# A change to a kernel

A Trainium2 kernel in raw Bass for eight cores. Each change is traced through the code before it is run; then its result is given, and at the end why.

## The inputs

From the reference program:

~~~python
kernel_name = 'mk_cond_seq_d2_seqx_r2_253ef5'
~~~

The reference program's inputs, by name, type and shape, before any split over the cores:

~~~text
x: float32 [4, 1024, 512]
itok_B_34_63: int32 [4]
fside_Bx16xSxS_0: float32 [4, 16, 1024, 1024]
condB_theta: float32 [4]
condB_phi: float32 [4]
mask_Bx1xSxS_bk0: bool [4, 1, 1024, 1024]
L0_cond_W_ada: float32 [512, 1024]
L0_cond_b_ada: float32 [1024]
L0_cond_Wq: float32 [512, 512]
L0_cond_bq: float32 [512]
L0_cond_Wk: float32 [512, 512]
L0_cond_bk: float32 [512]
L0_cond_Wv: float32 [512, 512]
L0_cond_bv: float32 [512]
L0_cond_Wo: float32 [512, 512]
L0_cond_bo: float32 [512]
L0_cond_W1: float32 [512, 2048]
L0_cond_b1: float32 [2048]
L0_cond_W2: float32 [2048, 512]
L0_cond_b2: float32 [512]
L0_cond_g2: float32 [512]
L0_cond_beta2: float32 [512]
~~~

## The kernel

This version passes the check below. Parts that the changes do not touch are left out, as marked.

~~~python
import math
import numpy as np
import concourse.bass as bass
from concourse import mybir
from concourse.alu_op_type import AluOpType as ALU
ACT = mybir.ActivationFunctionType
F32 = mybir.dt.float32
F32R = mybir.dt.float32r
BF16 = mybir.dt.bfloat16
U8 = mybir.dt.uint8
I32 = mybir.dt.int32
CORES = 8
P = 128
B, S, D, H, F = 4, 1024, 512, 16, 2048
SHARE = CORES // B
OWN = S // SHARE
CH = 512
NC = S // CH
DH = D // H
KT = D // P
FT = F // P
GH = P // DH
NG = H // GH
NT = OWN // P
NK = S // P
UNITS = NG * NT
STEPS = UNITS * GH
HALVES = 2 * UNITS
HALF = D // 2
TERMS = 3
RING = 13
PROJ = 1 + NC
# ... lines 33 to 39 left out
GELU = 1.702
LAG = 2
NU = 4
# ... lines 43 to 49 stand in the diff
def wait_if(eng, sem, value):
    if value > 0:
        eng.wait_ge(sem, value)
class Memory:
# ... lines 54 to 59 left out
    def put(self, place, name, shape, dt=F32):
        return self.nc.alloc_sbuf_tensor_at(name, shape, dt, offset=self.base + place)
# ... lines 62 to 64 left out
def build_program(nc, io):
    mem = Memory(nc)
    new, put = mem.new, mem.put
    ident = new("ident", [P, P])
# ... lines 69 to 92 left out
    at_q, at_k = mem.room(8 * KB), [mem.room(8 * KB) for _ in range(2)]
    at_v, at_ring = mem.room(16 * KB), mem.room(RING * 4 * KB)
    at_probT, at_mask, at_c = mem.room(32 * KB), mem.room(8 * KB), mem.room(16 * KB)
# ... lines 96 to 99 left out
    wqk = [put(at_wqk + p * 4 * KB, f"wqk{p}", [P, 2, KT, P], F32R) for p in range(2)]
    wqk_raw = put(at_wraw, "wqk_raw", [P, 2, KT, P])
# ... lines 102 to 107 left out
    xin = [put(at_probT + (16 + 8 * c) * KB, f"xin{c}", [P, NK // 2, D]) for c in range(NC)]
# ... lines 109 to 111 left out
    wv = [put(at_c + p * 8 * KB, f"wv{p}", [P, KT, D], F32R) for p in range(2)]
    bv = put(at_bv, "bv", [P, D])
    wo_raw = put(at_x[1] + 8 * KB, "wo_raw", [P, KT, D])
    wo = [put(a, f"wo{p}", [P, KT, D], F32R) for p, a in enumerate((at_k[0], at_wqk))]
    bo, b2 = (put(at_wraw + i * 2 * KB, n, [P, D]) for i, n in enumerate(("bo", "b2")))
    x2 = put(at_mask, "x2", [P, NT, D])
    hn = put(at_stage, "hn", [P, D])
    hfull = put(at_stage + 2 * KB, "hfull", [P, KT, P])
# ... lines 120 to 129 stand in the diff
    ps_x, ps_ctx = (nc.alloc_psum_tensor(n, [P, CH], F32) for n in ("ps_x", "ps_ctx"))
    ps_o = [ps_x, ps_x, ps_pT[0], ps_x]
    ps_u = [ps_pT[1], ps_ctx, ps_pT[0], ps_x]
    sem = nc.alloc_semaphore
    cond_loaded, bv_loaded, wv_loaded, mask_loaded = (sem(n) for n in ("cond_loaded", "bv_loaded", "wv_loaded", "mask_loaded"))
    ada_loaded = [sem(f"ada_loaded{kt}") for kt in range(KT)]
    x_loaded = [sem(f"x_loaded{i}") for i in range(NK // 2)]
    wqk_loaded, wo_loaded, rows_loaded = (sem(n) for n in ("wqk_loaded", "wo_loaded", "rows_loaded"))
    bias_loaded = [sem(f"bias_loaded{r}") for r in range(RING)]
    w_loaded = [sem(f"w_loaded{r}") for r in range(WRING)]
    out_stored = sem("out_stored")
    ident_step, cond_step, ang_ready, sin_done, cexp_done, silu_done = (sem(n) for n in (
        "ident_step", "cond_step", "ang_ready", "sin_done", "cexp_done", "silu_done"))
    eps_set, mom_done, std_done, nmr_done, ln_step, xn_own, xn_other = (sem(n) for n in (
        "eps_set", "mom_done", "std_done", "nmr_done", "ln_step", "xn_own", "xn_other"))
    ada_mm, ada_copied, ada_turned, ada_done, bqs_done = (sem(n) for n in ("ada_mm", "ada_copied", "ada_turned", "ada_done", "bqs_done"))
    xT_ready, xfull_done, x_hi, x_lo = (sem(n) for n in ("xT_ready", "xfull_done", "x_hi", "x_lo"))
    wv_hi, wv_lo, v_mm, v_done = (sem(n) for n in ("wv_hi", "wv_lo", "v_mm", "v_done"))
    wq_hi, wk_hi, wq_lo, wk_lo = (sem(n) for n in ("wq_hi", "wk_hi", "wq_lo", "wk_lo"))
    proj_mm, proj_hi, proj_lo = (sem(n) for n in ("proj_mm", "proj_hi", "proj_lo"))
    mask_done, mask_added, qk_done, half_done, max_done, exp_done = (sem(n) for n in (
        "mask_done", "mask_added", "qk_done", "half_done", "max_done", "exp_done"))
    pT_ready = sem("pT_ready")
    pT_out = [sem(f"pT_out{h}") for h in range(2)]
    rinv_done, rb_turned, rbT_out, pv_done, cn_done, c_hi, c_lo, poison_done = (sem(n) for n in (
        "rinv_done", "rb_turned", "rbT_out", "pv_done", "cn_done", "c_hi", "c_lo", "poison_done"))
    wo_hi, wo_lo, o_mm, x2_done, ln2_step, mom2_done, std2_done, hn_done = (sem(n) for n in (
        "wo_hi", "wo_lo", "o_mm", "x2_done", "ln2_step", "mom2_done", "std2_done", "hn_done"))
    hT_ready, h_aff, h_late, h_hi, h_lo = (sem(n) for n in ("hT_ready", "h_aff", "h_late", "h_hi", "h_lo"))
    w_hi, w_lo, u_mm, sig_done, u_done, u_hi, u_lo = (sem(n) for n in ("w_hi", "w_lo", "u_mm", "sig_done", "u_done", "u_hi", "u_lo"))
    b1s_done, nsin_done, x2b_done, y_mm, y_done, cos_done, rot_done, out_done = (sem(n) for n in (
        "b1s_done", "nsin_done", "x2b_done", "y_mm", "y_done", "cos_done", "rot_done", "out_done"))
# ... lines 162 to 168 stand in the diff
    for a, first in ((2, 7), (3, 15)):
# ... lines 170 to 184 stand in the diff
    def bias_of(n):
        a, i = divmod(n, PROJ)
        return bqs[:, a:a + 1] if i == 0 else bk[:, a:a + 1]
    def proj_bank(n):
        return early_bank[("proj", n)][:] if n < PROJ else ps_x[:]
    def turned_unit(g):
        w = g // 2 - 1
        return w if 0 <= w < UNITS else None
# ... lines 193 to 198 left out
    C_LAG = 6
    AHEAD = WRING - LAG + 1
    ROTATE_AT = range(4, 4 + 2 * NT, 2)
    EARLY_T = 2
    block = nc.Block()
    with block:
        @block.sync
        def _(sp):
            def load_x(i):
                c, r = divmod(i, NK // 4)
                sp.dma_start(xin[c][:, 2 * r:2 * r + 2, :], io["x"][:, 2 * i:2 * i + 2, :]).then_inc(x_loaded[i], 16)
            def load_wqk(a):
                if a:
                    sp.wait_ge(wq_lo, a)
                    sp.wait_ge(wk_lo, a)
                sp.dma_start(wqk_raw[:], io["wqk"][a]).then_inc(wqk_loaded, 16)
            def load_bias(s):
                un, j = divmod(s, GH)
                a, t = divmod(un, NT)
                if s >= RING:
                    sp.wait_ge(pT_ready, 2 * (s - RING + 1))
                sp.dma_start(row[s % RING][:], io["bias"][a * GH + j, t * P:(t + 1) * P, :]).then_inc(bias_loaded[s % RING], 16)
            def load_w(f):
                r = f % WRING
                if f >= WRING:
                    sp.wait_ge(w_lo, f - WRING + 1)
# ... lines 225 to 231 stand in the diff
            load_x(0)
            load_x(1)
            for kt in range(KT):
                sp.dma_start(ada[:, kt], io["W_ada"][kt * P:(kt + 1) * P, :]).then_inc(ada_loaded[kt], 16)
# ... lines 236 to 238 left out
            sp.dma_start(wv_raw[:], io["Wv"]).then_inc(wv_loaded, 16)
            sp.dma_start(mask8[:], io["mask"]).then_inc(mask_loaded, 16)
            sp.dma_start(bv[:], io["bv"].partition_broadcast(P)).then_inc(bv_loaded, 16)
# ... lines 242 to 244 left out
            for s in range(GH, RING):
                load_bias(s)
            for g in range(HALVES):
                w = turned_unit(g)
                if w is not None:
                    for s in range(GH * w + 2 * (g % 2), GH * w + 2 * (g % 2) + 2):
                        if s + RING < STEPS:
# ... lines 252 to 263 stand in the diff
                load_w(f)
            for t in range(NT):
                sp.wait_ge(out_done, t + 1)
                sp.dma_start(io["out"][t * P:(t + 1) * P, :], out_sb[:, t, :]).then_inc(out_stored, 16)
            sp.wait_ge(out_stored, 16 * NT)
        @block.gpsimd
        def _(pool):
            pool.memset(ident[:], 0.0).then_inc(ident_step, 1)
            pool.wait_ge(ident_step, 1)
            pool.affine_select(out=ident[:], in_=ident[:], compare_op=ALU.not_equal, fill=1.0, base=0,
                               pattern=[[-1, P]], channel_multiplier=1).then_inc(ident_step, 1)
            pool.wait_ge(ident_step, 2)
            pool.tensor_copy(identr[:], ident[:]).then_inc(ident_step, 1)
# ... lines 277 to 282 stand in the diff
                cols = slice(t * P, (t + 1) * P)
                pool.tensor_tensor(ctx[1][:, a, cols], cn[:, w % NCN, :], ctx[0][:, a, cols].bitcast(F32), ALU.subtract).then_inc(c_lo, 1)
            def low_w(f):
                r = f % WRING
                pool.wait_ge(w_hi, f + 1)
                pool.tensor_tensor(w_part[r][1][:], w_raw[r][:], w_part[r][0][:].bitcast(F32), ALU.subtract).then_inc(w_lo, 1)
            for kt in range(KT):
                pool.wait_ge(wv_hi, kt + 1)
                pool.tensor_tensor(wv[1][:, kt], wv_raw[:, kt], wv[0][:, kt].bitcast(F32), ALU.subtract).then_inc(wv_lo, 1)
            for s in range(STEPS):
                un, j = divmod(s, GH)
                if j == 0 and un < NT:
                    pool.wait_ge(mask_done, un + 1)
                pool.wait_ge(bias_loaded[s % RING], 16 * (s // RING + 1))
                pool.tensor_tensor(row[s % RING][:], row[s % RING][:], maskneg[:, un % NT, :], ALU.add).then_inc(mask_added, 1)
# ... lines 298 to 314 stand in the diff
                pool.tensor_tensor(x2[:, t, :], x2[:, t, :], b2[:], ALU.add).then_inc(x2b_done, 1)
        @block.tensor
        def _(pe):
            def project(n, lo, hi):
                a, i = divmod(n, PROJ)
                c = max(i - 1, 0)
                if lo == 0:
                    pe.wait_ge(wk_lo if i else wq_lo, a + 1)
# ... lines 323 to 328 left out
                if hi == len(todo):
                    mm.then_inc(proj_mm, 1)
            def values_of(i):
                c, r = divmod(i, NK // 2)
                for kt in range(KT):
                    if i == 0:
                        pe.wait_ge(wv_lo, kt + 1)
                    for x, y in SPLIT:
# ... lines 337 to 350 stand in the diff
                a, t = divmod(un, NT)
                if g % (2 * NT) == 0:
                    pe.wait_ge(proj_lo, PROJ * (a + 1))
# ... lines 354 to 363 left out
            def turn(s):
                pe.wait_ge(exp_done, s + 1)
                for half in range(2):
                    wait_if(pe, pT_out[half], s)
                    for m in range(NK // 2):
                        kt = half * (NK // 2) + m
                        tr = pe.transpose(ps_pT[half][:, m * P:(m + 1) * P], row[s % RING][:, kt * P:(kt + 1) * P], ident[:])
                    tr.then_inc(pT_ready, 1)
            def turn_rb(w):
# ... lines 373 to 376 left out
                for j in range(GH):
                    tr = pe.matmul(ps_ctx[j * DH:(j + 1) * DH, P:2 * P], rinv[:, w % 2, j:j + 1].to_broadcast([P, DH]), ident[:], start=True, stop=True)
                    tr.then_inc(rb_turned, 1)
            def context(w, tiles):
# ... lines 381 to 392 left out
                if NK - 1 in tiles:
                    mm.then_inc(pv_done, 1)
            def output(t):
                if t == 0:
                    pe.wait_ge(proj_lo, PROJ * NG)
                elif t == 2:
                    for half in range(2):
                        pe.wait_ge(pT_out[half], STEPS)
                else:
                    pe.wait_ge(x2_done, t - (t > 2))
                for kt in range(KT):
# ... lines 404 to 410 stand in the diff
                        mm = pe.matmul(ps_o[t][:], ctx[x][:, kt, t * P:(t + 1) * P], wo[y][:, kt, :], start=False,
                                       stop=(kt == KT - 1 and x == 1), skip_group_check=True)
                mm.then_inc(o_mm, 1)
            def turn_h(t):
                pe.wait_ge(hn_done, t + 1)
                pe.wait_ge(max_done, STEPS)
                for kt in range(KT):
                    tr = pe.transpose(ps_s[t][:, kt * P:(kt + 1) * P], hn[:, kt * P:(kt + 1) * P], ident[:])
                tr.then_inc(hT_ready, 1)
            def keep_warm(n):
                for _ in range(n):
                    pe.transpose(ps_pT[0][:, 0:P], ident[:], ident[:])
            pe.wait_ge(ident_step, 3)
            keep_warm(WARM_X)
# ... lines 425 to 441 stand in the diff
            project(1, 0, PROJ_MM)
            pe.wait_ge(proj_lo, 1)
# ... lines 444 to 456 stand in the diff
                if g < HALVES:
                    scores(g)
                for i in V_AT.get(g, ()):
# ... lines 460 to 466 stand in the diff
                if w1 is not None:
                    turn(GH * w1 + 2 * half)
                if w2 is not None:
                    context(w2, range(half * NK // 2, (half + 1) * NK // 2))
                if w1 is not None:
                    turn(GH * w1 + 2 * half + 1)
                if g in PROJ_AT:
                    n, lo, hi = PROJ_AT[g]
                    if lo == 0:
                        if n == PROJ:
                            pe.wait_ge(v_done, NK)
                        pe.wait_ge(proj_lo, n)
# ... lines 479 to 484 stand in the diff
                    pe.wait_ge(w_lo, f + 1)
                    wait_if(pe, u_done, f - len(ps_u) + 1)
                if lo == 0 and f < len(ps_u):
                    pe.wait_ge(*((pT_out[1], STEPS), (cn_done, UNITS), (x2_done, NT - 1), (x2_done, NT))[f])
                pe.wait_ge(h_lo, hi)
                for kt in range(KT):
                    for x, y in SPLIT:
                        mm = pe.matmul(ps_u[f % len(ps_u)][:, cols], w_part[r][x][:, 0, kt * P:(kt + 1) * P], hT[y][:, kt, cols],
                                       start=(kt == 0 and x + y == 0), stop=(kt == KT - 1 and x == 1))
                if hi == NT:
                    mm.then_inc(u_mm, 1)
            def second(f, t):
                if t == 0:
                    pe.wait_ge(u_lo, f + 1)
                for x, y in SPLIT:
# ... lines 500 to 527 stand in the diff
            eng.wait_ge(pT_ready, 2 * s + half + 1)
            wait_if(eng, pv_done, un - 1)
            do(probT[un % 2][:, j, half * (NK // 2):(half + 1) * (NK // 2), :],
               ps_pT[half][:].rearrange("p (m q) -> p m q", q=P)).then_inc(pT_out[half], 1)
        @block.vector
        def _(dve):
# ... lines 534 to 575 left out
            def normalise_x(i):
# ... lines 577 to 579 left out
                if c:
                    for k in range(2):
                        m = 2 * i + k
                        dve.scalar_tensor_tensor(out=nmr[:, m:m + 1], in0=mom[:, m, 0:1], scalar=-1.0, in1=rstd[:, m:m + 1],
                                                 op0=ALU.mult, op1=ALU.mult).then_inc(nmr_done, 1)
                    return
                for k in range(2):
                    m = 2 * i + k
                    dve.tensor_scalar(xin[c][:, 2 * r + k, :], xin[c][:, 2 * r + k, :], mom[:, m, 0:1], rstd[:, m:m + 1],
                                      ALU.subtract, ALU.mult).then_inc(xn_own, 1)
            def parts_own(kt):
                dve.wait_ge(xfull_done, kt + 1)
                dve.tensor_copy(xT[0][0][:, kt, :], xfull[kt % 2][:]).then_inc(x_hi, 1)
                dve.wait_ge(x_hi, kt + 1)
                dve.tensor_tensor(xT[0][1][:, kt, :], xfull[kt % 2][:], xT[0][0][:, kt, :].bitcast(F32), ALU.subtract).then_inc(x_lo, 1)
            def low_other(kt):
                dve.wait_ge(x_hi, KT + kt + 1)
                dve.tensor_tensor(xT[1][1][:, kt, :], ps_s[kt][:], xT[1][0][:, kt, :].bitcast(F32), ALU.subtract).then_inc(x_lo, 1)
            def low_wq(a):
                dve.wait_ge(wq_hi, a + 1)
                dve.scalar_tensor_tensor(out=wqk[1][:, 0].rearrange("p k n -> p (k n)"), in0=wqk_raw[:, 0].rearrange("p k n -> p (k n)"), scalar=SC,
                                         in1=wqk[0][:, 0].rearrange("p k n -> p (k n)").bitcast(F32),
                                         op0=ALU.mult, op1=ALU.subtract).then_inc(wq_lo, 1)
            def low_wk(a):
                dve.wait_ge(wk_hi, a + 1)
                dve.tensor_tensor(wqk[1][:, 1], wqk_raw[:, 1], wqk[0][:, 1].bitcast(F32), ALU.subtract).then_inc(wk_lo, 1)
            def low_w(f):
                r = f % WRING
                dve.wait_ge(w_hi, f + 1)
                dve.tensor_tensor(w_part[r][1][:], w_raw[r][:], w_part[r][0][:].bitcast(F32), ALU.subtract).then_inc(w_lo, 1)
            def low_proj(n):
                dve.wait_ge(proj_hi, n + 1)
                dve.scalar_tensor_tensor(out=part_of(n, 1), in0=proj_bank(n), scalar=bias_of(n), in1=part_of(n, 0).bitcast(F32),
                                         op0=ALU.add, op1=ALU.subtract).then_inc(proj_lo, 1)
            def add_bv(i):
                dve.wait_ge(v_mm, i + 1)
                if i == 0:
                    dve.wait_ge(bv_loaded, 16)
                dve.tensor_tensor(vst[:, i, :], early_bank[("v", i)][:], bv[:], ALU.add).then_inc(v_done, 1)
# ... lines 619 to 652 left out
            add_bv(0)
            low_other(0)
            add_bv(1)
            for kt in range(1, KT):
                low_other(kt)
# ... lines 658 to 665 stand in the diff
                keys = slice(half * CH, (half + 1) * CH)
                dve.wait_ge(qk_done, g + 1)
                if half == 0:
                    dve.wait_ge(mask_added, s + 1)
                    dve.tensor_tensor_reduce(row[s % RING][:, keys], ps_s[j][:], row[s % RING][:, keys], -1.0, 3.0e38, ALU.add,
# ... lines 671 to 679 left out
            def finish_context(w):
                dve.wait_ge(pv_done, w + 1)
                dve.wait_ge(rbT_out, w + 1)
                wait_if(dve, c_lo, w - NCN + 1)
                dve.tensor_tensor(cn[:, w % NCN, :], ps_ctx[:, 0:P], rbT[:], ALU.mult).then_inc(cn_done, 1)
            def out_of(s, half):
                if not on_act(s, half):
                    copy_out(dve, dve.tensor_copy, s, half)
# ... lines 688 to 692 left out
            def residual(t):
                dve.wait_ge(o_mm, t + 1)
                dve.wait_ge(rows_loaded, 16 * 2)
                dve.wait_ge(mask_added, STEPS)
                if t == 0:
                    first_head = negmax[:, 0:GH * NT].rearrange("p (t j) -> p t j", j=GH)[:, :, 0]
                    dve.tensor_scalar(poison[:], first_head, -MASKED, 0.0, ALU.mult, ALU.mult).then_inc(poison_done, 1)
                    dve.wait_ge(poison_done, 1)
                dve.scalar_tensor_tensor(out=x2[:, t, :], in0=ps_o[t][:], scalar=poison[:, t:t + 1], in1=bo[:], op0=ALU.add, op1=ALU.add
                                         ).then_inc(x2_done, 1)
                dve.wait_ge(x2_done, t + 1)
                ln2_link(dve.bn_stats(stats2[:, t, :], x2[:, t, :]))
                dve.bn_aggr(mom2[:, t, :], stats2[:, t, :]).then_inc(mom2_done, 1)
            def normalise_h(t):
                dve.wait_ge(std2_done, t + 1)
                ln2_link(dve.reciprocal(rstd2[:, t:t + 1], rstd2[:, t:t + 1]))
                wait_if(dve, hT_ready, t)
                dve.tensor_scalar(hn[:], x2[:, t, :], mom2[:, t, 0:1], rstd2[:, t:t + 1], ALU.subtract, ALU.mult).then_inc(hn_done, 1)
            def low_h(t):
# ... lines 712 to 720 stand in the diff
                    dve.tensor_scalar(hfull[:, kt, :], ps_s[t][:, kt * P:(kt + 1) * P], g2[:, kt:kt + 1], beta2[:, kt:kt + 1],
                                      ALU.mult, ALU.add).then_inc(h_late, 1)
# ... lines 723 to 730 stand in the diff
                softmax_in(g, 1)
                if w1 is not None:
                    out_of(GH * w1 + 2 * half, 1)
                    if half == 1:
                        inverse(w1)
# ... lines 736 to 770 stand in the diff
            def add_sine(t, yv, ov, m, e):
                sn = (trig[:, 0, 2 + m:3 + m], nsin[:, m:m + 1])[e]
                return dve.scalar_tensor_tensor(out=ov[:, :, m, e], in0=yv[:, :, m, 1 - e], scalar=sn,
                                                in1=ov[:, :, m, e], op0=ALU.mult, op1=ALU.add)
# ... lines 775 to 782 left out
            for f in range(FT):
# ... lines 784 to 787 left out
                dve.scalar_tensor_tensor(out=uf[f % 2][:], in0=ps_u[f % len(ps_u)][:], scalar=b1[:, f:f + 1], in1=sig[f % 2][:],
                                         op0=ALU.add, op1=ALU.mult).then_inc(u_done, 1)
                dve.wait_ge(u_hi, f + 1)
                dve.tensor_tensor(u[f % NU][1][:], uf[f % 2][:], u[f % NU][0][:].bitcast(F32), ALU.subtract).then_inc(u_lo, 1)
                if WRING <= f + AHEAD < FT:
# ... lines 793 to 799 stand in the diff
                    dve.scalar_tensor_tensor(out=ov[:, :, m, :], in0=yv[:, :, m, :], scalar=trig[:, 1, 2 + m:3 + m],
                                             in1=ov[:, :, m, :], op0=ALU.mult, op1=ALU.add).then_inc(y_done, 1)
# ... lines 802 to 806 left out
            for t in range(NT):
                finish(t)
        @block.scalar
        def _(act):
            def root_x(i):
                act.wait_ge(mom_done, i + 1)
                act.activation(rstd[:, 2 * i:2 * i + 2], mom[:, 2 * i:2 * i + 2, 1], ACT.Sqrt, bias=eps[:, 0:1]).then_inc(std_done, 1)
            def high_wq(a):
                act.wait_ge(wqk_loaded, 16 * (a + 1))
                wait_if(act, proj_mm, PROJ * (a - 1) + 1 if a else 0)
                act.activation(wqk[0][:, 0], wqk_raw[:, 0], ACT.Copy, scale=SC).then_inc(wq_hi, 1)
            def high_wk(a):
                act.wait_ge(wqk_loaded, 16 * (a + 1))
                wait_if(act, proj_mm, PROJ * a)
                act.copy(wqk[0][:, 1], wqk_raw[:, 1]).then_inc(wk_hi, 1)
            def high_proj(n):
                act.wait_ge(proj_mm, n + 1)
                if n == 0:
                    act.wait_ge(bqs_done, 1)
                if n == PROJ + 1:
                    act.wait_ge(wv_lo, KT)
                act.activation(part_of(n, 0), proj_bank(n), ACT.Identity, bias=bias_of(n)).then_inc(proj_hi, 1)
            def turn_mask(t):
                if t == 0:
                    act.wait_ge(mask_loaded, 16)
                act.activation(maskneg[:, t, :], mask8[:, t, :], ACT.Copy, scale=MASKED).then_inc(mask_done, 1)
            def normal_x(m):
                act.wait_ge(nmr_done, m - NK // 2 + 1)
                act.activation(xin[1][:, m - NK // 2, :], xin[1][:, m - NK // 2, :], ACT.Identity,
                               scale=rstd[:, m:m + 1], bias=nmr[:, m:m + 1]).then_inc(xn_other, 1)
            def full_own(kt):
                act.wait_ge(xT_ready, kt + 1)
# ... lines 839 to 884 left out
            def out_of(s):
                for half in range(2):
                    if on_act(s, half):
                        copy_out(act, act.copy, s, half)
            def rb_out(w):
                act.wait_ge(rb_turned, GH * (w + 1))
                wait_if(act, cn_done, w)
                act.copy(rbT[:], ps_ctx[:, P:2 * P]).then_inc(rbT_out, 1)
            def high_context(w):
                a, t = divmod(w, NT)
                act.wait_ge(cn_done, w + 1)
                if w == 0:
# ... lines 897 to 915 stand in the diff
                act.activation(rstd2[:, t:t + 1], mom2[:, t, 1:2], ACT.Sqrt, bias=eps[:, 0:1]).then_inc(std2_done, 1)
            def affine_h(t):
                act.wait_ge(hT_ready, t + 1)
                wait_if(act, h_lo, t)
                for kt in range(KT):
                    aff = act.activation(hfull[:, kt, :], ps_s[t][:, kt * P:(kt + 1) * P], ACT.Identity,
# ... lines 922 to 928 stand in the diff
                act.copy(hT[0][:, :, t * P:(t + 1) * P], hfull[:]).then_inc(h_hi, 1)
            for g in range(HALVES):
                half = g % 2
                w0, w1 = g // 2, turned_unit(g)
                if half == 0 and w1 is not None:
                    exponential(GH * w1 + 2)
                    if weighted_unit(g) is not None:
                        rb_out(weighted_unit(g))
# ... lines 937 to 941 left out
                if half == 1:
# ... lines 943 to 946 left out
                    if w1 is not None:
                        out_of(GH * w1 + 3)
                if g in PROJ_AT and PROJ_AT[g][2] == PROJ_MM:
                    high_proj(PROJ_AT[g][0])
                if g in WQ_AT:
# ... lines 952 to 985 stand in the diff
            def cosines(t):
                act.wait_ge(x2b_done, t + 1)
                act.wait_ge(pv_done, UNITS)
                for m in range(2):
                    mul = act.activation(out_sb[:, t, :].rearrange("p (g m e) -> p g m e", m=2, e=2)[:, :, m, :],
                                         x2[:, t, :].rearrange("p (g m e) -> p g m e", m=2, e=2)[:, :, m, :], ACT.Copy,
                                         scale=trig[:, 1, 2 + m:3 + m])
                mul.then_inc(cos_done, 1)
            for f in range(FT):
# ... lines 995 to 998 left out
                act.activation(sig[f % 2][:], ps_u[f % len(ps_u)][:], ACT.Sigmoid, scale=GELU, bias=b1s[:, f:f + 1]).then_inc(sig_done, 1)
                act.wait_ge(u_done, f + 1)
                wait_if(act, y_mm, NT * (f - NU + 1))
                act.copy(u[f % NU][0][:], uf[f % 2][:]).then_inc(u_hi, 1)
                if WRING <= f + AHEAD < FT:
                    split_w(f + AHEAD)
def kernel(**inputs):
# ... lines 1006 to 1034 left out
    io = {n: nc.dram_tensor(f"in_{n}", a.shape, mybir.dt.from_np(a.dtype), kind="ExternalInput").ap() for n, a in arrays[0].items()}
    io["out"] = nc.dram_tensor("out", [OWN, D], F32, kind="ExternalOutput").ap()
# ... lines 1037 to 1043 left out
~~~

## The check

Each version is built for the chip and then run in the instruction-level simulator with its race detector on. The run must end, and the outputs must be finite and agree with the reference within bounds. A version can fail by a data race, a semaphore race, a deadlock, NaN or inf, wrong values, a read of memory that it has not written, or a refusal by the build. The simulator fills memory that was never written with NaN and refuses most reads of bytes that still belong to an earlier tile.

## Change 1, to the kernel above

~~~diff
--- before.py
+++ after.py
@@ -43,7 +43,7 @@
 WRING = 4
 NCN = 4
 ADA_W = DH
-WARM_X, WARM_PROJ = 43, 10
+WARM_X, WARM_ADA, WARM_PROJ = 58, 6, 14
 KB = 1024
 PARAMS = (("freq", HALF // P), ("turns", 2), ("b_ada", 2 * KT), ("bq", NG), ("bk", NG), ("b1", FT), ("g2", KT), ("beta2", KT))
 SPLIT = ((0, 0), (0, 1), (1, 0))
@@ -120,10 +120,11 @@
     hT = [put(at_probT + p * 8 * KB, f"hT{p}", [P, KT, OWN], F32R) for p in range(2)]
     w_raw = [put(at_x[1] + r * 4 * KB, f"w_raw{r}", [P, 2, D]) for r in range(WRING)]
     w_part = [[put(a + p * 4 * KB, f"w_part{r}_{p}", [P, 2, D], F32R) for p in range(2)]
-              for r, a in enumerate((at_k[1], at_q, at_probT + 16 * KB, at_probT + 24 * KB))]
-    u = [[put(at_ring + (2 * r + p) * 2 * KB, f"u{r}_{p}", [P, OWN], F32R) for p in range(2)] for r in range(NU)]
-    sig = [put(at_ring + (2 * NU + r) * 2 * KB, f"sig{r}", [P, OWN]) for r in range(2)]
-    uf = [put(at_ring + (2 * NU + 2 + r) * 2 * KB, f"uf{r}", [P, OWN]) for r in range(2)]
+              for r, a in enumerate((at_ring, at_ring + 8 * KB, at_k[1], at_q))]
+    at_u = at_ring + 16 * KB
+    u = [[put(at_u + (2 * r + p) * 2 * KB, f"u{r}_{p}", [P, OWN], F32R) for p in range(2)] for r in range(NU)]
+    sig = [put(at_u + (2 * NU + r) * 2 * KB, f"sig{r}", [P, OWN]) for r in range(2)]
+    uf = [put(at_u + (2 * NU + 2 + r) * 2 * KB, f"uf{r}", [P, OWN]) for r in range(2)]
     out_sb = put(at_v, "out_sb", [P, NT, D])
     ps_s = [nc.alloc_psum_tensor(f"ps_s{j}", [P, CH], F32) for j in range(GH)]
     ps_pT = [nc.alloc_psum_tensor(f"ps_pT{r}", [P, CH], F32) for r in range(2)]
@@ -162,7 +163,7 @@
     SC = 1.0 / math.sqrt(DH)
     EARLY = [("proj", 0), ("proj", 1), ("v", 0), ("v", 1), ("v", 2), ("v", 3), ("proj", 2)]
     TURN_AT = 4
-    V_AT = {0: (4, 5), 1: (6, 7)}
+    V_AT = {0: (5,), 1: (6, 7)}
     early_bank = {("proj", 0): ps_x, ("proj", 1): ps_ctx, ("v", 0): ps_x, ("v", 1): ps_ctx, ("v", 2): ps_x,
                   ("v", 3): ps_ctx, ("proj", 2): ps_x, ("v", 4): ps_ctx, ("v", 5): ps_x, ("v", 6): ps_ctx, ("v", 7): ps_x}
     PROJ_AT = {2: (3, 0, 12), 3: (4, 0, 6), 4: (4, 6, 12), 5: (5, 0, 6), 6: (5, 6, 12)}
@@ -170,15 +171,13 @@
         for i, (start, n) in enumerate(((first, 2), (first + 2, 3), (first + 5, 3))):
             for k in range(n):
                 PROJ_AT[start + k] = (PROJ * a + i, k * PROJ_MM // n, (k + 1) * PROJ_MM // n)
-    WQ_AT, WK_AT = {4: 2, 12: 3}, {6: 2, 15: 3}
-    WO_AT, WO_PIECES = 25, 5
+    WQ_AT, WK_AT = {4: 2, 12: 3}, {7: 2, 15: 3}
+    POOL_WQK_AT = {1: (12, 12), 2: (22, 26), 3: (38, 43)}
+    WO_AT, WO_LOAD_AT = 26, 23
     FIRST_O = UNITS - NT
     OUTPUT_AT = {2 * FIRST_O + 6: 0, 2 * FIRST_O + 8: 1}
     def on_act(s, half):
         return half == 0 or s % GH == 1
-    def wo_piece(x, i):
-        lo, hi = (i * KT * D // WO_PIECES // 2 * 2, (i + 1) * KT * D // WO_PIECES // 2 * 2)
-        return x[:].rearrange("p k n -> p (k n)")[:, lo:hi]
     def part_of(n, p):
         a, i = divmod(n, PROJ)
         return qp[a % 2][p][:] if i == 0 else kp[a % 2][p][:, (i - 1) * CH:i * CH]
@@ -225,7 +224,7 @@
                 elif r < 2:
                     sp.wait_ge(proj_mm, NG * PROJ)
                 else:
-                    sp.wait_ge(wo_lo, WO_PIECES)
+                    sp.wait_ge(wo_lo, KT)
                 sp.dma_start(w_raw[r][:], io["W12"][f]).then_inc(w_loaded[r], 16)
             sp.dma_start(tok_i[:], io["tok"]).then_inc(cond_loaded, 16)
             sp.dma_start(small["params"][:], io["params"]).then_inc(cond_loaded, 16)
@@ -252,12 +251,17 @@
                             load_bias(s + RING)
                 if g in (2, 8):
                     load_wqk(2 if g == 2 else 3)
-                if g == 23:
-                    sp.wait_ge(proj_mm, NG * PROJ)
-                    sp.dma_start(wo_raw[:], io["Wo"]).then_inc(wo_loaded, 16)
+                if WO_LOAD_AT <= g < WO_LOAD_AT + KT:
+                    i = g - WO_LOAD_AT
+                    if i == 0:
+                        sp.wait_ge(proj_mm, NG * PROJ)
+                    sp.dma_start(wo_raw[:, i], io["Wo"][:, i]).then_inc(wo_loaded, 16)
+                if g == WO_LOAD_AT + KT:
                     sp.wait_ge(wk_lo, NG)
+                    sp.wait_ge(wq_lo, NG)
                     for dst, n in ((bo, "bo"), (b2, "b2")):
                         sp.dma_start(dst[:], io[n].partition_broadcast(P)).then_inc(rows_loaded, 16)
+                if g == WO_LOAD_AT + KT + 1:
                     load_w(0)
                     load_w(1)
             for f in range(2, FT):
@@ -277,6 +281,14 @@
             def low_wk(a):
                 pool.wait_ge(wk_hi, a + 1)
                 pool.tensor_tensor(wqk[1][:, 1], wqk_raw[:, 1], wqk[0][:, 1].bitcast(F32), ALU.subtract).then_inc(wk_lo, 1)
+            def low_wq(a):
+                pool.wait_ge(wq_hi, a + 1)
+                pool.scalar_tensor_tensor(out=wqk[1][:, 0].rearrange("p k n -> p (k n)"), in0=wqk_raw[:, 0].rearrange("p k n -> p (k n)"), scalar=SC,
+                                          in1=wqk[0][:, 0].rearrange("p k n -> p (k n)").bitcast(F32),
+                                          op0=ALU.mult, op1=ALU.subtract).then_inc(wq_lo, 1)
+            def low_wo(kt):
+                pool.wait_ge(wo_hi, kt + 1)
+                pool.tensor_tensor(wo[1][:, kt], wo_raw[:, kt], wo[0][:, kt].bitcast(F32), ALU.subtract).then_inc(wo_lo, 1)
             def low_context(w):
                 pool.wait_ge(c_hi, w + 1)
                 a, t = divmod(w, NT)
@@ -298,17 +310,25 @@
                 if s == GH - 1:
                     pool.tensor_scalar(b1s[:], b1, GELU, None, ALU.mult).then_inc(b1s_done, 1)
                     pool.tensor_scalar(nsin[:], trig[:, 0, 2:4], -1.0, None, ALU.mult).then_inc(nsin_done, 1)
-                for g, a in WK_AT.items():
-                    if s == 2 * g + 12:
+                for a, (first, second) in POOL_WQK_AT.items():
+                    if s == first:
+                        low_wq(a)
+                    if s == second:
                         low_wk(a)
                 if j == 1 and un >= C_LAG:
                     low_context(un - C_LAG)
-            for w in range(UNITS - C_LAG, UNITS - 1):
+            for w in range(UNITS - C_LAG, FIRST_O):
                 low_context(w)
+            for kt in range(KT):
+                low_wo(kt)
+            low_context(UNITS - 4)
+            low_context(UNITS - 3)
             low_w(0)
+            low_context(UNITS - 2)
+            low_w(1)
             low_context(UNITS - 1)
-            for f in range(1, WRING):
-                low_w(f)
+            low_w(2)
+            low_w(3)
             for t in range(NT):
                 pool.wait_ge(hn_done, t + 1)
                 pool.wait_ge(rows_loaded, 16 * 2)
@@ -337,14 +357,20 @@
                         mm = pe.matmul(early_bank[("v", i)][:], xT[c][x][:, kt, r * P:(r + 1) * P], wv[y][:, kt, :],
                                        start=(kt == 0 and x + y == 0), stop=(kt == KT - 1 and x == 1))
                 mm.then_inc(v_mm, 1)
-            def turn_x(c, lo, hi):
-                for kt in range(lo, hi):
-                    if c:
-                        pe.wait_ge(xfull_done, kt + 1)
+            def turn_own(first):
+                for r in range(first, first + 2):
+                    pe.wait_ge(xn_own, r + 1)
+                    for kt in range(KT):
+                        tr = pe.transpose(ps_s[kt][:, r * P:(r + 1) * P], xin[0][:, r, kt * P:(kt + 1) * P], ident[:])
+                        if r == NK // 2 - 1:
+                            tr.then_inc(xT_ready, 1)
+            def turn_other():
+                for kt in range(KT):
+                    pe.wait_ge(xfull_done, kt + 1)
                     for r in range(NK // 2):
                         if kt == 0:
-                            pe.wait_ge(xn_other if c else xn_own, r + 1)
-                        tr = pe.transpose(ps_s[kt][:, r * P:(r + 1) * P], xin[c][:, r, kt * P:(kt + 1) * P], ident[:])
+                            pe.wait_ge(xn_other, r + 1)
+                        tr = pe.transpose(ps_s[kt][:, r * P:(r + 1) * P], xin[1][:, r, kt * P:(kt + 1) * P], ident[:])
                     tr.then_inc(xT_ready, 1)
             def scores(g):
                 un, half = divmod(g, 2)
@@ -404,7 +430,7 @@
                     for part in range(2):
                         pe.matmul(ps_o[t][:, kt * P:(kt + 1) * P], xT[0][part][:, kt, t * P:(t + 1) * P], identr[:],
                                   start=(kt == 0 and part == 0), stop=False, skip_group_check=True)
-                pe.wait_ge(wo_lo, WO_PIECES)
+                pe.wait_ge(wo_lo, KT)
                 pe.wait_ge(c_lo, FIRST_O + t + 1)
                 for kt in range(KT):
                     for x, y in SPLIT:
@@ -425,17 +451,19 @@
             pe.wait_ge(silu_done, 4)
             quarter = 2 * D // NG
             for kt in range(KT):
+                if kt == 1 or kt == 2:
+                    keep_warm(WARM_ADA)
+                if kt == 2 or kt == 3:
+                    turn_own(2 * (kt - 2))
                 pe.wait_ge(ada_loaded[kt], 16)
                 for m in range(NG):
                     mm = pe.matmul(ps_x[m * ADA_W:(m + 1) * ADA_W, 0:quarter], silu[:, kt, :],
                                    ada[:, kt, m * quarter:(m + 1) * quarter], start=(kt == 0), stop=(kt == KT - 1))
             mm.then_inc(ada_mm, 1)
-            turn_x(0, 0, KT // 2)
             pe.wait_ge(ada_copied, 1)
             for m in range(2):
                 tr = pe.transpose(ps_ctx[:, m * P:(m + 1) * P], ada_row[:, m * P:(m + 1) * P], ident[:])
             tr.then_inc(ada_turned, 1)
-            turn_x(0, KT // 2, KT)
             keep_warm(WARM_PROJ)
             pe.wait_ge(ada_done, 1)
             project(0, 0, PROJ_MM)
@@ -444,13 +472,15 @@
             values_of(0)
             pe.wait_ge(proj_lo, 2)
             values_of(1)
-            turn_x(1, 0, KT)
+            turn_other()
             pe.wait_ge(v_done, 1)
             values_of(2)
             pe.wait_ge(v_done, 2)
             values_of(3)
             pe.wait_ge(v_done, 3)
             project(2, 0, PROJ_MM)
+            pe.wait_ge(v_done, 4)
+            values_of(4)
             for g in range(HALVES + 2):
                 w1, w2 = turned_unit(g), weighted_unit(g)
                 half = g % 2
@@ -460,7 +490,7 @@
                     if i == 5:
                         pe.wait_ge(proj_lo, PROJ)
                     else:
-                        pe.wait_ge(v_done, {4: 4, 6: 5, 7: 6}[i])
+                        pe.wait_ge(v_done, i - 1)
                     values_of(i)
                 if w2 is not None and half == 0:
                     turn_rb(w2)
@@ -479,6 +509,8 @@
                     project(n, lo, hi)
                 if g in OUTPUT_AT:
                     output(OUTPUT_AT[g])
+                if g == HALVES:
+                    turn_h(0)
             def hidden(f, lo, hi):
                 r, cols = f % WRING, slice(lo * P, hi * P)
                 if lo == 0:
@@ -500,28 +532,31 @@
                     mm = pe.matmul(ps_s[t][:], u[f % NU][x][:, t * P:(t + 1) * P], w_part[f % WRING][y][:, 1, :],
                                    start=(f == 0 and x + y == 0), stop=(f == FT - 1 and x == 1))
                 mm.then_inc(y_mm, 1)
-            turn_h(0)
+            turn_h(1)
             turn_rb(UNITS - 1)
             output(2)
             context(UNITS - 1, range(NK))
-            turn_h(1)
             hidden(0, 0, EARLY_T)
-            output(3)
             hidden(1, 0, EARLY_T)
             turn_h(2)
+            output(3)
             hidden(2, 0, EARLY_T)
             hidden(3, 0, EARLY_T)
             turn_h(3)
-            for f in range(FT + LAG):
-                if f < len(ps_u):
-                    hidden(f, EARLY_T, NT)
-                elif f < FT:
-                    hidden(f, 0, NT)
-                if LAG <= f < FT + LAG - 2:
+            for f in range(len(ps_u)):
+                hidden(f, EARLY_T, NT)
+                if f >= LAG:
                     for t in range(NT):
                         second(f - LAG, t)
+            for f in range(len(ps_u), FT - 1):
+                hidden(f, 0, NT)
+                for t in range(NT if f < FT - 2 else NT // 2):
+                    second(f - LAG, t)
+            hidden(FT - 1, 0, NT)
+            for t in range(NT // 2, NT):
+                second(FT - 2 - LAG, t)
             for t in range(NT):
-                for f in range(FT - 2, FT):
+                for f in range(FT - 3, FT):
                     second(f, t)
         def copy_out(eng, do, s, half):
             un, j = divmod(s, GH)
@@ -658,8 +693,6 @@
             add_bv(2)
             add_bv(3)
             low_proj(2)
-            low_wq(1)
-            low_wk(1)
             def softmax_in(g, j):
                 un, half = divmod(g, 2)
                 s = GH * un + j
@@ -712,9 +745,6 @@
                 dve.wait_ge(h_hi, t + 1)
                 cols = slice(t * P, (t + 1) * P)
                 dve.tensor_tensor(hT[1][:, :, cols], hfull[:], hT[0][:, :, cols].bitcast(F32), ALU.subtract).then_inc(h_lo, 1)
-            def low_wo(i):
-                dve.wait_ge(wo_hi, i + 1)
-                dve.tensor_tensor(wo_piece(wo[1], i), wo_piece(wo_raw, i), wo_piece(wo[0], i).bitcast(F32), ALU.subtract).then_inc(wo_lo, 1)
             def affine_h(t):
                 dve.wait_ge(hT_ready, t + 1)
                 for kt in range(KT):
@@ -723,8 +753,8 @@
             for g in range(HALVES):
                 w1, w3 = turned_unit(g), finished_unit(g)
                 half = g % 2
-                if g == 1:
-                    add_bv(5)
+                if g == 0:
+                    add_bv(4)
                 if g == 2:
                     add_bv(7)
                 softmax_in(g, 0)
@@ -736,35 +766,31 @@
                 softmax_in(g, 2)
                 softmax_in(g, 3)
                 if g < 2:
-                    add_bv(4 + 2 * g)
+                    add_bv(5 + g)
                 if w1 is not None:
                     out_of(GH * w1 + 2 * half + 1, 1)
                 if w3 is not None:
                     finish_context(w3)
                 if g in PROJ_AT and PROJ_AT[g][2] == PROJ_MM:
                     low_proj(PROJ_AT[g][0])
-                if g in WQ_AT:
-                    low_wq(WQ_AT[g])
-                if 0 <= g - WO_AT < WO_PIECES:
-                    low_wo(g - WO_AT)
+                if g == HALVES - 1:
+                    residual(0)
             out_of(STEPS - 4, 1)
-            residual(0)
             out_of(STEPS - 3, 1)
             inverse(UNITS - 1)
+            normalise_h(0)
+            residual(1)
             out_of(STEPS - 2, 1)
-            normalise_h(0)
             out_of(STEPS - 1, 1)
             finish_context(UNITS - 2)
-            residual(1)
+            low_h(0)
             normalise_h(1)
-            low_h(0)
             residual(2)
+            low_h(1)
             finish_context(UNITS - 1)
             normalise_h(2)
-            low_h(1)
-            affine_h(2)
+            low_h(2)
             residual(3)
-            low_h(2)
             normalise_h(3)
             affine_h(3)
             low_h(3)
@@ -793,7 +819,7 @@
                     low_w(f + AHEAD)
             def finish(t):
                 dve.wait_ge(rot_done, t + 1)
-                dve.wait_ge(y_mm, NT * (FT - 2) + 2 * (t + 1))
+                dve.wait_ge(y_mm, NT * (FT - 3) + 3 * (t + 1))
                 yv = ps_s[t][:].rearrange("p (g m e) -> p g m e", m=2, e=2)
                 ov = out_sb[:, t, :].rearrange("p (g m e) -> p g m e", m=2, e=2)
                 for m in range(2):
@@ -897,19 +923,19 @@
                     act.wait_ge(v_mm, NK)
                 act.copy(ctx[0][:, a, t * P:(t + 1) * P], cn[:, w % NCN, :]).then_inc(c_hi, 1)
             def high_wo(i):
-                act.wait_ge(wo_loaded, 16)
+                act.wait_ge(wo_loaded, 16 * (i + 1))
                 act.wait_ge(qk_done, 2 * (UNITS - NT))
                 act.wait_ge(proj_mm, NG * PROJ)
-                act.copy(wo_piece(wo[0], i), wo_piece(wo_raw, i)).then_inc(wo_hi, 1)
+                act.copy(wo[0][:, i], wo_raw[:, i]).then_inc(wo_hi, 1)
             def split_w(f):
                 r = f % WRING
                 act.wait_ge(w_loaded[r], 16 * (f // WRING + 1))
                 if f >= WRING:
                     act.wait_ge(y_mm, NT * (f - WRING + 1))
                 elif r < 2:
+                    act.wait_ge(pT_ready, 2 * (RING * (STEPS // RING) + 2 * (r + 1)))
+                else:
                     act.wait_ge(qk_done, HALVES)
-                else:
-                    act.wait_ge(pv_done, UNITS)
                 act.copy(w_part[r][0][:], w_raw[r][:]).then_inc(w_hi, 1)
             def root_h(t):
                 act.wait_ge(mom2_done, t + 1)
@@ -922,7 +948,7 @@
                                          scale=g2[:, kt:kt + 1], bias=beta2[:, kt:kt + 1])
                 aff.then_inc(h_aff, 1)
             def high_h(t):
-                if t < 2:
+                if t < NT - 1:
                     act.wait_ge(h_aff, t + 1)
                 if t == 0:
                     act.wait_ge(pv_done, UNITS - 1)
@@ -952,34 +978,34 @@
                     high_wq(WQ_AT[g])
                 if g in WK_AT:
                     high_wk(WK_AT[g])
-                if 0 <= g - WO_AT < WO_PIECES:
+                if 0 <= g - WO_AT < KT:
                     high_wo(g - WO_AT)
             exponential(STEPS - 2)
             rb_out(UNITS - 2)
+            high_context(UNITS - 3)
             out_of(STEPS - 4)
-            high_context(UNITS - 3)
             exponential(STEPS - 1)
             out_of(STEPS - 3)
-            out_of(STEPS - 2)
             root_h(0)
             split_w(0)
+            out_of(STEPS - 2)
             out_of(STEPS - 1)
             high_context(UNITS - 2)
-            rb_out(UNITS - 1)
             affine_h(0)
             high_h(0)
             root_h(1)
-            high_context(UNITS - 1)
+            rb_out(UNITS - 1)
             split_w(1)
             affine_h(1)
             high_h(1)
+            high_context(UNITS - 1)
+            split_w(2)
             root_h(2)
-            split_w(2)
+            affine_h(2)
+            high_h(2)
+            split_w(3)
+            root_h(3)
             act.wait_ge(h_late, KT)
-            high_h(2)
-            root_h(3)
-            split_w(3)
-            act.wait_ge(h_late, 2 * KT)
             high_h(3)
             act.activation(quo[:], eps[:], ACT.Sigmoid)
             act.wait_ge(b1s_done, 1)
~~~

### Trace

1. Hunks in order.
- Warm-up constants.
- `w_part`, `u`, `sig`, `uf` move inside `at_ring`, `at_k[1]`, `at_q`.
- `V_AT`, `WK_AT`, `POOL_WQK_AT`, `WO_AT = 26`, `WO_LOAD_AT = 23`; `wo_piece` removed.
- `load_w` for slots 2 and 3 waits `wo_lo` KT.
- SP splits the `wo_raw` load into four DMAs on `wo_loaded`; rows move to g=27, `load_w(0)` and `load_w(1)` to g=28.
- GpSimd gains `low_wq`, `low_wo` and a new tail.
- PE: `turn_own`, `turn_other`, early `values_of(4)`, new tail, new `second` order.
- DVE loses `low_wq(1)`, `low_wk(1)`, `low_wo`, `affine_h(2)`; `finish` count changes.
- ACT: `high_wo` thresholds, `split_w` waits, tail order, `high_h` waits.

2. Constants: DH=32, GH=4, NG=4, NT=4, UNITS=16, STEPS=64, HALVES=32, PROJ=3, KT=4, FT=16.

3. Does `w_part` overwrite live ring rows? Rows are 4 KB. `w_part[0]` covers slots 0 and 1, last used by steps 52 and 53. `split_w(0)` waits `pT_ready` 2*(52+2)=108, which means steps 0..53 are turned. `w_part[1]` covers slots 2 and 3, steps 54 and 55; the wait is 112. Both match. `u` takes slots 4..7, `sig` 8, `uf` 9 (ends at 40 of 52 KB). Their writers follow `u_mm`, which PE reaches after every turn, and matmuls complete in program order.

4. `w_part[2]` on `at_k[1]` and `w_part[3]` on `at_q` hold the last group's keys and queries. `act.wait_ge(qk_done, HALVES)` covers all scores.

5. `wo_raw` against `w_raw[2..3]`: `sp.wait_ge(wo_lo, KT)`, and each `wo_lo` follows its `wo_hi`, so both readers are finished. `wo[1]` over `wqk`: ACT waits `proj_mm` 12 before `wo_hi`. `bo` and `b2` over `wqk_raw`: waits on both `wk_lo` and `wq_lo` 4 stand before them.

6. Does `wo_loaded` still identify a particular DMA? The old code had one DMA and `wait_ge(wo_loaded, 16)`. Now SP runs, at g=23, 24, 25, 26, `sp.dma_start(wo_raw[:, i], io["Wo"][:, i]).then_inc(wo_loaded, 16)`. Between them SP waits only in `load_bias`: at g=24 for steps 57 and 58, `pT_ready` up to 92; at g=25 for 59 and 60; at g=26 for 61 and 62. None depends on `wo_loaded` or `wo_hi`. The `proj_mm` wait stands only at i=0.

7. The reader: ACT at g=26 runs `high_wo(0)`, `act.wait_ge(wo_loaded, 16 * (i + 1))` = 16, then g=27 waits 32, g=28 waits 48, g=29 waits 64. ACT does not consume piece 0 before SP issues piece 1. Two to four DMAs can therefore be in flight on one semaphore. The Trainium skill's page "DMA: Bandwidth & Descriptors" says a DMA's 16 increments come one per engine as each finishes, and that with two in flight on one semaphore the lower threshold can be met by a mix. Here 16 may be reached by, say, 12 increments of piece 0 and 4 of piece 1. Being on the same SP queue gives no completion order. Only the last wait, 64, is unambiguous.

8. Is there a hidden order between pieces? The other streams keep the discipline: `ada_loaded[kt]`, `x_loaded[i]`, `bias_loaded[s % RING]` and `w_loaded[r]` are separate semaphores, and `load_wqk(a)` waits `wq_lo` and `wk_lo` a before reusing `wqk_loaded`. `rows_loaded` is waited only at its total, 32. The `wo_loaded` stream alone has partial thresholds with no order between increments. This stands as a semaphore ambiguity, with an unordered read of `wo_raw[:, 0]` behind it.

9. GpSimd `low_wq` at s=12, 22, 38. Step 12 needs bias 12, loaded without a ring wait. Step 22 needs `turn(9)` at g=6, while project 6 starts at g=7. Step 26 needs `turn(13)` at g=8, and SP issues bias 26 before its `load_wqk(3)` wait. Step 38 needs `turn(25)` at g=14, project 9 at g=15. Step 43 needs `turn(30)` at g=17, ahead of project 10 there. No cycle shows; `turn_mask` placement for step 12 is left out. All operands of the `scalar_tensor_tensor` are in SBUF, so no PSUM rule is broken. Whether GpSimd takes that form, the Trainium skill does not say.

10. Early banks: v4 goes into `ps_ctx` after `v_done` 4, whose last reader was v3. v5 uses `ps_x` after `proj_lo` 3; v6 waits `v_done` 5, v7 waits 6. DVE adds 4 at the start of g=0, 5 at its end, 6 at g=1, 7 at g=2. Consistent. `turn_own` writes `ps_s` while the ada group is open in `ps_x`; those are different banks. The DVE order that feeds `xn_own` there is left out.

11. Tail: PE `turn_h(0)` at g=32 needs `hn_done` 1. ACT reaches `root_h(0)` after turn(61), also at g=32 but earlier. `turn_h(1)` needs `root_h(1)`, which ACT runs before `rb_out(15)`; no cycle. `output(2)` needs `c_lo` 15, before GpSimd's `low_w(1)`. `output(3)` needs `c_lo` 16: ACT's `high_context(15)` follows `high_h(1)`, and DVE's `finish_context(15)` follows `low_h(1)`; both proceed. `hidden(3)` needs `x2_done` 4 after `output(3)`. `h_late` now totals KT, and the wait is KT.

12. `second`: f=2,3 give 0,1; f=4..13 give 2..11; 12 is split around `hidden(15)`; 13..15 are done per tile. Before the final loop `y_mm` is 52, and `finish` waits 52+3(t+1). `split_w(15)` and `u` of 15 need 48, reached before `hidden(14)`. Sound.

13. Weighing: placement, banks and tail order close on printed waits. The `wo_loaded` stream does not: the waits at 16, 32 and 48 can be met by increments of later pieces on any schedule in which SP runs ahead, and nothing printed prevents that. The forecast is that the race detector reports a semaphore race there, at the first `high_wo`; the data race behind it ranks second, and an unseen early-phase stall or a refused GpSimd form is less likely.

Verdict before the run: it fails with a semaphore race (chance of passing: 14 in 100).

### Result

The version was refused by the build.

~~~text
ValueError: I-402: Engine Pool is invalid for TensorScalarPtr instruction. Must be DVE. A scalar_tensor_tensor runs only on the Vector engine (DVE), and the compiler refuses the program. Use nc.vector.scalar_tensor_tensor
  line 1063, in kernel: build_program(nc, io)
  line 273, in build_program: @block.gpsimd
  line 315, in _: low_wq(a)
  line 286, in low_wq: pool.scalar_tensor_tensor(out=wqk[1][:, 0].rearrange("p k n -> p (k n)"), in0=wqk_raw[:, 0].rearrange("p k n -> p (k n)"), scalar=SC,
~~~

## Trying a fix

The build refuses `pool.scalar_tensor_tensor`, which runs only on the Vector engine. Line 286 is that instruction inside the new GpSimd `low_wq`, and line 315 its call for s == first, reached first at s=12 with a=1. No printed GpSimd line has another. The added definition sets it off. A repair must supply raw times SC minus the high part on GpSimd: an fp32 `tensor_scalar` in place in `wqk_raw[:, 0]`, a wait on its completion, then a `tensor_tensor` subtract. Returning it to DVE would undo the move. ACT has read that half before `wq_hi`, and SP reloads it only after `wq_lo`. Separately, step 7's `wo_loaded` fault would be hidden behind the refusal: waits at 16, 32 and 48 over four unordered DMAs. Each piece needs its own semaphore.

~~~diff
--- before.py
+++ after.py
@@ -136,5 +136,6 @@
     ada_loaded = [sem(f"ada_loaded{kt}") for kt in range(KT)]
     x_loaded = [sem(f"x_loaded{i}") for i in range(NK // 2)]
-    wqk_loaded, wo_loaded, rows_loaded = (sem(n) for n in ("wqk_loaded", "wo_loaded", "rows_loaded"))
+    wqk_loaded, wq_scaled, rows_loaded = (sem(n) for n in ("wqk_loaded", "wq_scaled", "rows_loaded"))
+    wo_loaded = [sem(f"wo_loaded{kt}") for kt in range(KT)]
     bias_loaded = [sem(f"bias_loaded{r}") for r in range(RING)]
     w_loaded = [sem(f"w_loaded{r}") for r in range(WRING)]
@@ -256,5 +257,5 @@
                     if i == 0:
                         sp.wait_ge(proj_mm, NG * PROJ)
-                    sp.dma_start(wo_raw[:, i], io["Wo"][:, i]).then_inc(wo_loaded, 16)
+                    sp.dma_start(wo_raw[:, i], io["Wo"][:, i]).then_inc(wo_loaded[i], 16)
                 if g == WO_LOAD_AT + KT:
                     sp.wait_ge(wk_lo, NG)
@@ -284,7 +285,7 @@
             def low_wq(a):
                 pool.wait_ge(wq_hi, a + 1)
-                pool.scalar_tensor_tensor(out=wqk[1][:, 0].rearrange("p k n -> p (k n)"), in0=wqk_raw[:, 0].rearrange("p k n -> p (k n)"), scalar=SC,
-                                          in1=wqk[0][:, 0].rearrange("p k n -> p (k n)").bitcast(F32),
-                                          op0=ALU.mult, op1=ALU.subtract).then_inc(wq_lo, 1)
+                pool.tensor_scalar(wqk_raw[:, 0], wqk_raw[:, 0], SC, None, ALU.mult).then_inc(wq_scaled, 1)
+                pool.wait_ge(wq_scaled, a)
+                pool.tensor_tensor(wqk[1][:, 0], wqk_raw[:, 0], wqk[0][:, 0].bitcast(F32), ALU.subtract).then_inc(wq_lo, 1)
             def low_wo(kt):
                 pool.wait_ge(wo_hi, kt + 1)
@@ -924,5 +925,5 @@
                 act.copy(ctx[0][:, a, t * P:(t + 1) * P], cn[:, w % NCN, :]).then_inc(c_hi, 1)
             def high_wo(i):
-                act.wait_ge(wo_loaded, 16 * (i + 1))
+                act.wait_ge(wo_loaded[i], 16)
                 act.wait_ge(qk_done, 2 * (UNITS - NT))
                 act.wait_ge(proj_mm, NG * PROJ)
~~~

Both GpSimd forms already stand elsewhere in the kernel. The GpSimd calls run for a = 1, 2, 3, so `wq_scaled` reaches exactly a before each wait. The intermediate stays fp32, so the low part survives. Each `wo_loaded` semaphore now counts one DMA. The patch adds four semaphores and no SBUF. What remains is the large reordering, whose early and tail parts rest partly on left-out lines; a race or deadlock there is the main risk, but the printed orders close. Chance of passing: 72 in 100.

The patched version passed the check.

The run confirms that the build accepts both GpSimd forms and that the whole version passes; it was not run on a chip. The patch cures the refusal and keeps the move, giving up only the fused form for a second GpSimd instruction and a wait. The `wo_loaded` edit was not tested alone. "Each piece needs its own semaphore" is too strong: waiting for the total of 64 would also serve.

## Why change 1 failed

The deciding rule comes from the build: the fused operation belongs to the Vector engine alone, wherever its operands lie. Before the change the same expression stood under `dve.` in the printed `low_wq`, so the engine protected it. That form carried the factor SC because `wqk_raw[:, 0]` held the unscaled weights, while `wqk[0][:, 0]` held the scaled high part. Any split form has to bring both operands to the same scale before it subtracts.

On a chip. The build refuses this version, so no program exists and nothing reaches a chip.

The trace in hindsight. Step 9 reached the deciding line and left the question of the engine open. It tested only the operands' memory, and step 13 then ranked "a refused GpSimd form" as less likely. An open question was treated as a small risk.

The printed code gave the warning. Every other `scalar_tensor_tensor` shown is issued by `dve`, while `pool` issues `tensor_tensor`, `tensor_scalar`, `tensor_copy`, `memset` and `affine_select`. The change moved this call between engines with its operation unchanged. A build refusal also comes before anything the race detector could report, so it should have been weighed first.

The fault of steps 6 to 8 was never run. Its argument holds: a later piece's increment is ordered neither after the wait at a partial threshold nor after the increments which that wait counts. The patched version gives each piece its own semaphore, but its pass does not show what the detector would have reported with one.

To carry over. When a change moves a compute call from one engine to another, check first that the new engine accepts that operation, separately from where its operands lie. Settle an open answer there before weighing a race, because the build decides before any run.
